# A change to a kernel

A Trainium2 kernel in Tile. Each change is traced through the code before it is run; then its result is given, and at the end why.

## The reference

~~~python
import numpy as np
import jax
import jax.numpy as jnp
def _softmax(x, axis=-1):
    return jax.nn.softmax(x, axis=axis)
def _gelu(x):
    return jax.nn.gelu(x, approximate=True)
def _silu(x):
    return jax.nn.silu(x)
def _sigmoid(x):
    return jax.nn.sigmoid(x)
def _layernorm(x, axis=-1, eps=1e-05):
    m = jnp.mean(x, axis=axis, keepdims=True)
    v = jnp.var(x, axis=axis, keepdims=True)
    return (x - m) / jnp.sqrt(v + eps)
def _scatter_add(tgt, idx, src, axis=0):
    return tgt.at[idx].add(src)
def _segment_sum(src, seg, n):
    return jax.ops.segment_sum(src, seg, n)
kernel_name = 'mk_prb_d1_jaxref_r4_58ec1c'
def setup_inputs(seed: int=0):
    np.random.seed(seed)
    _w = jnp.asarray
    def _L0_attn_setup():
        import jax, jax.numpy as jnp
        import numpy as np
        NUM_HEADS = 16
        D_MODEL = 256
        HEAD_DIM = D_MODEL // NUM_HEADS
        EPS = 1e-06
        def _feature_map(x):
            return jax.nn.elu(x) + 1.0
        key = jax.random.key(seed)
        ks = jax.random.split(key, 9)
        B, S, D = (4, 2048, D_MODEL)
        scale = 1.0 / np.sqrt(D)
        inputs_q = jax.random.normal(ks[0], (B, S, D), dtype=jnp.float32)
        Wq = jax.random.normal(ks[1], (D, D), dtype=jnp.float32) * scale
        Wk = jax.random.normal(ks[2], (D, D), dtype=jnp.float32) * scale
        Wv = jax.random.normal(ks[3], (D, D), dtype=jnp.float32) * scale
        Wo = jax.random.normal(ks[4], (D, D), dtype=jnp.float32) * scale
        bq = jnp.zeros((D,), jnp.float32)
        bk = jnp.zeros((D,), jnp.float32)
        bv = jnp.zeros((D,), jnp.float32)
        bo = jnp.zeros((D,), jnp.float32)
        return {'inputs_q': inputs_q, 'Wq': Wq, 'bq': bq, 'Wk': Wk, 'bk': bk, 'Wv': Wv, 'bv': bv, 'Wo': Wo, 'bo': bo}
    _L0_attn_in = _L0_attn_setup()
    def _L0_ffn_setup():
        import jax, jax.numpy as jnp
        import numpy as np
        MODEL_DIM = 256
        HIDDEN = 512
        NUM_GROUPS = 2
        EXPERTS_PER_GP = 4
        NUM_EXPERTS = NUM_GROUPS * EXPERTS_PER_GP
        TOP_K = 2
        B, T = (2, 512)
        def _swiglu(x):
            a, b = jnp.split(x, 2, axis=-1)
            return jax.nn.silu(a) * b
        key = jax.random.key(seed)
        ks = jax.random.split(key, 7)
        s = 0.02
        return {'x': jax.random.normal(ks[0], (B, T, MODEL_DIM), jnp.float32), 'w_in': jax.random.normal(ks[1], (HIDDEN * 2, MODEL_DIM), jnp.float32) * s, 'w_out': jax.random.normal(ks[2], (MODEL_DIM, HIDDEN), jnp.float32) * s, 'w1': jax.random.normal(ks[3], (HIDDEN * 2, MODEL_DIM), jnp.float32) * s, 'w2': jax.random.normal(ks[4], (NUM_EXPERTS, MODEL_DIM, HIDDEN), jnp.float32) * s, 'wg': jax.random.normal(ks[5], (NUM_GROUPS, MODEL_DIM), jnp.float32) * s, 'we': jax.random.normal(ks[6], (NUM_EXPERTS, MODEL_DIM), jnp.float32) * s, 'gb': jnp.zeros((NUM_GROUPS,), jnp.float32), 'eb': jnp.zeros((NUM_EXPERTS,), jnp.float32)}
    _L0_ffn_in = _L0_ffn_setup()
    _d = {'L0_attn_inputs_q': _L0_attn_in['inputs_q'], 'L0_attn_Wq': _L0_attn_in['Wq'], 'L0_attn_bq': _L0_attn_in['bq'], 'L0_attn_Wk': _L0_attn_in['Wk'], 'L0_attn_bk': _L0_attn_in['bk'], 'L0_attn_Wv': _L0_attn_in['Wv'], 'L0_attn_bv': _L0_attn_in['bv'], 'L0_attn_Wo': _L0_attn_in['Wo'], 'L0_attn_bo': _L0_attn_in['bo'], 'L0_ffn_w_in': _L0_ffn_in['w_in'], 'L0_ffn_w_out': _L0_ffn_in['w_out'], 'L0_ffn_w1': _L0_ffn_in['w1'], 'L0_ffn_w2': _L0_ffn_in['w2'], 'L0_ffn_wg': _L0_ffn_in['wg'], 'L0_ffn_we': _L0_ffn_in['we'], 'L0_ffn_gb': _L0_ffn_in['gb'], 'L0_ffn_eb': _L0_ffn_in['eb']}
    _x0 = _d['L0_attn_inputs_q']
    _d['L0_attn_inputs_q'] = jax.random.normal(jax.random.fold_in(jax.random.key(seed), 1), (16, 512, 256), dtype=_x0.dtype)
    del _x0
    return _d
def reference(L0_attn_inputs_q, L0_attn_Wq, L0_attn_bq, L0_attn_Wk, L0_attn_bk, L0_attn_Wv, L0_attn_bv, L0_attn_Wo, L0_attn_bo, L0_ffn_w_in, L0_ffn_w_out, L0_ffn_w1, L0_ffn_w2, L0_ffn_wg, L0_ffn_we, L0_ffn_gb, L0_ffn_eb):
    def _L0_attn_ref(inputs_q, Wq, bq, Wk, bk, Wv, bv, Wo, bo):
        import jax, jax.numpy as jnp
        import numpy as np
        NUM_HEADS = 16
        D_MODEL = 256
        HEAD_DIM = D_MODEL // NUM_HEADS
        EPS = 1e-06
        def _feature_map(x):
            return jax.nn.elu(x) + 1.0
        B, S, D = inputs_q.shape
        H, Dh = (NUM_HEADS, HEAD_DIM)
        q = (inputs_q @ Wq + bq).reshape(B, S, H, Dh)
        k = (inputs_q @ Wk + bk).reshape(B, S, H, Dh)
        v = (inputs_q @ Wv + bv).reshape(B, S, H, Dh)
        q = _feature_map(q)
        k = _feature_map(k)
        kv = jnp.einsum('bkhd,bkhm->bhdm', k, v)
        out = jnp.einsum('bqhd,bhdm->bqhm', q, kv)
        normalizer = jnp.einsum('bqhd,bkhd->bqh', q, k)
        normalizer = jnp.maximum(normalizer, EPS)
        out = out / normalizer[..., None]
        out = out.reshape(B, S, D)
        return out @ Wo + bo
    def _L0_ffn_ref(x, w_in, w_out, w1, w2, wg, we, gb, eb):
        import jax, jax.numpy as jnp
        import numpy as np
        MODEL_DIM = 256
        HIDDEN = 512
        NUM_GROUPS = 2
        EXPERTS_PER_GP = 4
        NUM_EXPERTS = NUM_GROUPS * EXPERTS_PER_GP
        TOP_K = 2
        B, T = (2, 512)
        def _swiglu(x):
            a, b = jnp.split(x, 2, axis=-1)
            return jax.nn.silu(a) * b
        Bs, Ts, C = x.shape
        S = Bs * Ts
        flat = x.reshape(S, C)
        shared = _swiglu(flat @ w_in.T) @ w_out.T
        g_probs = jax.nn.softmax(flat @ wg.T + gb, axis=-1)
        g_idx = jnp.argmax(g_probs, axis=-1)
        e_logits = flat @ we.T + eb
        egid = jnp.arange(NUM_EXPERTS) // EXPERTS_PER_GP
        masked = jnp.where(g_idx[:, None] == egid[None, :], e_logits, -jnp.inf)
        e_probs = jax.nn.softmax(masked, axis=-1)
        g_prob = jnp.take_along_axis(g_probs, g_idx[:, None], axis=1)
        p_expert = e_probs * g_prob
        topv, topi = jax.lax.top_k(p_expert, TOP_K)
        w_se = jnp.zeros((S, NUM_EXPERTS), x.dtype).at[jnp.arange(S)[:, None], topi].add(topv)
        h = _swiglu(flat @ w1.T)
        routed = jnp.zeros_like(shared)
        for e in range(NUM_EXPERTS):
            routed = routed + h * w_se[:, e:e + 1] @ w2[e].T
        return (shared + routed).reshape(Bs, Ts, C)
    x = L0_attn_inputs_q
    xn = _layernorm(x, axis=-1)
    x = x + _L0_attn_ref(xn, L0_attn_Wq, L0_attn_bq, L0_attn_Wk, L0_attn_bk, L0_attn_Wv, L0_attn_bv, L0_attn_Wo, L0_attn_bo) + _L0_ffn_ref(xn, L0_ffn_w_in, L0_ffn_w_out, L0_ffn_w1, L0_ffn_w2, L0_ffn_wg, L0_ffn_we, L0_ffn_gb, L0_ffn_eb)
    return x
_drawn_inputs = setup_inputs
def setup_inputs(seed=0):
    import zlib
    import numpy as np
    out = dict(_drawn_inputs(seed))
    spreads = {'L0_attn_bq': (0.0, 2.0),
     'L0_attn_bk': (0.0, 2.0),
     'L0_attn_bv': (0.0, 0.8),
     'L0_attn_bo': (0.0, 0.8),
     'L0_ffn_gb': (0.0, 0.8),
     'L0_ffn_eb': (0.0, 0.8)}
    factors = {'L0_attn_Wq': 55.32,
     'L0_attn_Wk': 28.52,
     'L0_ffn_w1': 8.0,
     'L0_ffn_w2': 8.0,
     'L0_ffn_wg': 8.0,
     'L0_ffn_we': 8.0,
     'L0_attn_Wv': 8.0,
     'L0_attn_Wo': 5.575,
     'L0_ffn_w_in': 8.0,
     'L0_ffn_w_out': 8.0}
    for name, (base, spread) in spreads.items():
        noise = np.random.default_rng([zlib.crc32(name.encode()), seed]).standard_normal(out[name].shape)
        drawn = base * np.exp(spread * noise) if base else spread * noise
        out[name] = jnp.asarray(drawn.astype(out[name].dtype))
    for name, factor in factors.items():
        out[name] = (out[name] * factor).astype(out[name].dtype)
    return out
~~~

## The kernel

This version passes the check below. Parts that the changes do not touch are left out, as marked.

~~~python
import itertools
from contextlib import ExitStack, nullcontext
import concourse.bass as bass
import concourse.tile as tile
from concourse import mybir
from concourse._compat import with_exitstack
from concourse.bass import ts
from concourse.masks import make_identity
FP = mybir.dt.float32
AF = mybir.ActivationFunctionType
ALU = mybir.AluOpType
AX = mybir.AxisListType
P = 128
LN_EPS = 1e-5
ATT_EPS = 1e-6
@with_exitstack
def block_kernel(
    ctx: ExitStack,
    tc: tile.TileContext,
    x: bass.AP,
    wq: bass.AP,
    wk: bass.AP,
    wv: bass.AP,
    wo: bass.AP,
    bq: bass.AP,
    bk: bass.AP,
    bv: bass.AP,
    bo: bass.AP,
    w_in: bass.AP,
    w1: bass.AP,
    w_out: bass.AP,
    w2: bass.AP,
    wg: bass.AP,
    we: bass.AP,
    gb: bass.AP,
    eb: bass.AP,
    out: bass.AP,
):
    nc = tc.nc
    B, S, D = x.shape
    G = wg.shape[1]
    E = we.shape[1]
    EG = E // G
    HID = w_out.shape[0]
    DH = 16
    KD = D // P
    KH = HID // P
    NT = S // P
    assert G == 2 and EG == 4 and D == 256 and S == 512
    PAIRS = [(g * EG + i, g * EG + i + d) for g in range(G) for d in range(1, EG) for i in range(EG - d)]
    NP = len(PAIRS)
    GP = NP // G
    TT = B * NT
    TILES = TT + NP - 1
    LINE = [0, 1, 2, 3, 0, 2, 1, 3]
    SPOT = [0, 1, 2, 4, 6, 3]
    NL = len(LINE)
    BASE = D + 2
    ROW = HID + BASE
    SURE, STEP = 67, 4
    AHEAD = 3
    TR = 5
    LIST = TT * P
    WORDS = 8
    FREE = 2 * LIST
    const = ctx.enter_context(tc.tile_pool(name="const", bufs=1))
    wp = ctx.enter_context(tc.tile_pool(name="weights", bufs=1))
    keep = ctx.enter_context(tc.tile_pool(name="keep", bufs=1))
    work = ctx.enter_context(tc.tile_pool(name="work", bufs=2))
    one = ctx.enter_context(tc.tile_pool(name="one", bufs=1))
    small = ctx.enter_context(tc.tile_pool(name="small", bufs=2))
    dram = ctx.enter_context(tc.tile_pool(name="dram", bufs=1, space=bass.MemoryType.DRAM))
    ps_mm = ctx.enter_context(tc.tile_pool(name="ps_mm", bufs=6, space=bass.MemoryType.PSUM))
    ps_y = ctx.enter_context(tc.tile_pool(name="ps_y", bufs=2, space=bass.MemoryType.PSUM))
    U32 = mybir.dt.uint32
    h_d = dram.tile([TT * P, ROW], FP, name="h_d")
    lists_d = dram.tile([NP * TT + TILES - TT + 1, P * WORDS], U32, name="lists_d")
    xn_d = [dram.tile([S, D], FP, name=f"xn_d_{i}") for i in range(2)]
    q_d = [dram.tile([S, D], FP, name=f"q_d_{i}") for i in range(2)]
    out_rows = out.rearrange("b s d -> (b s) d")
    x_all, kk_all, qq_all, xn_all = (
        keep.tile([P, 2, NT, D], FP, name=f"{n}_all") for n in ("x", "kk", "qq", "xn")
    )
    hs_all = keep.tile([P, KH, S], FP, name="hs_all")
    def load_x(b, pieces=1):
        xt = x_all[:, b % 2]
        n = NT // pieces
        for i in range(pieces):
            tc.keep_in_program_order(nc.sync.dma_start(
                out=xt[:, ts(i, n), :], in_=x[b, ts(i, n * P), :].rearrange("(t p) d -> p t d", p=P)
            ))
        return xt
    Q = 32
    NQ = P // Q
    def by_quadrant(a):
        return a.rearrange("p (q c i) -> p c q i", q=NQ, i=Q)
    eps_sb = const.tile([P, 1], FP)
    nc.gpsimd.memset(eps_sb, LN_EPS)
    ident = const.tile([P, P], FP)
    make_identity(nc, ident)
    xs = {0: load_x(0, NT)}
    KR = D + E + G
    wkr_sb = wp.tile([P, KD, KR], FP)
    w2_sb = wp.tile([P, KH, G * NL * D], FP)
    LATE = G * NL - 4
    def spare(i, n=1):
        first = (LATE + 2 * (i % 2)) * D
        return w2_sb[:, i // 2, first : first + n * HID]
    nc.scalar.dma_start(out=wkr_sb[:, :, D : D + E], in_=we.rearrange("(p c) e -> p c e", p=P))
    nc.scalar.dma_start(out=wkr_sb[:, :, D + E : KR], in_=wg.rearrange("(p c) e -> p c e", p=P))
    nc.scalar.dma_start(out=wkr_sb[:, :, 0:D], in_=wk.rearrange("(p c) f -> p c f", p=P))
    root = const.tile([P, 1], FP)
# ... lines 113 to 115 left out
    bkr_sb = const.tile([P, KR], FP)
# ... lines 117 to 119 left out
    bq_sb = const.tile([P, D], FP)
    nc.gpsimd.dma_start(out=bq_sb, in_=bq.partition_broadcast(P))
    bv_sb = const.tile([P, KD], FP)
# ... lines 123 to 126 left out
    bo_sb = const.tile([P, D], FP)
# ... lines 128 to 130 left out
    SEVEN = 7
    w1_in = [spare(i) for i in range(SEVEN)]
    win_sb = wp.tile([P, SEVEN, HID], FP)
# ... lines 134 to 139 left out
        rows = w.rearrange("(p c) f -> p c f", p=P)
# ... lines 141 to 143 left out
    wv_sb = wp.tile([P, KD, D], FP)
# ... lines 145 to 149 left out
    wo_sb = wp.tile([P, KD, D], FP)
# ... lines 151 to 154 left out
    wout_sb = wp.tile([P, KH, D], FP)
    nc.sync.dma_start(out=wout_sb, in_=w_out.rearrange("(c p) d -> p c d", p=P))
    def load_expert(i):
        W = HID // NQ
        for q in range(NQ):
            tc.keep_in_program_order(nc.sync.dma_start(
                out=w2_sb[ts(q, Q), :, ts(i, D)],
                in_=w2[ts(q, W), i // NL * EG + LINE[i % NL], :].rearrange("(c j) d -> j c d", j=Q),
            ))
    ones = const.tile([P, P], FP)
    nc.gpsimd.memset(ones, 1.0)
    headmask = const.tile([P, P], FP)
# ... lines 167 to 174 left out
    BF = mybir.dt.bfloat16
    ones_bf = const.tile([P, P], BF)
    nc.gpsimd.memset(ones_bf, 1.0)
    before = const.tile([P, P], BF)
# ... lines 179 to 182 left out
    place = const.tile([P, NT * G, EG], FP)
    for j in range(EG):
        nc.gpsimd.memset(place[:, :, j : j + 1], float(j))
    ids = const.tile([P, TT], U32)
    nc.gpsimd.iota(ids, pattern=[[P, TT]], base=0, channel_multiplier=1)
    lists_at = const.tile([P, NP], FP)
    nc.gpsimd.iota(lists_at, pattern=[[LIST, NP]], base=0, channel_multiplier=0,
                   allow_small_or_imprecise_dtypes=True)
    row = const.tile([P, 1], FP)
    nc.gpsimd.iota(row, pattern=[[0, 1]], base=0, channel_multiplier=P,
                   allow_small_or_imprecise_dtypes=True)
    first_slot = const.tile([P, TR], FP)
    nc.gpsimd.iota(first_slot, pattern=[[P, TR]], base=0, channel_multiplier=TR * P,
                   allow_small_or_imprecise_dtypes=True)
    steps = const.tile([P, NP], FP)
# ... lines 198 to 200 left out
    hot = keep.tile([P, TT, NP], BF)
    ahead_of = keep.tile([P, TT + 1, NP], BF)
    nc.gpsimd.memset(ahead_of[:, 0, :], 0.0)
    last_xn, last_copy = [], []
    def turn(to, rows, tag, b, parts):
        blocks = work.tile([P, S // Q, KD * Q], FP, tag="blocks", name=f"{tag}_{b}")
        for q in range(NQ):
            nc.sync.dma_start(
                out=blocks[ts(q, Q)],
                in_=rows[:, ts(q, KD * Q)].rearrange("(n j) m -> j n m", j=Q),
            )
        def place():
            return nc.vector.transpose(
                to.rearrange("p c (n j) -> p n c j", j=Q),
                blocks.rearrange(f"p n {parts} -> p n c i", i=Q),
            )
        return place
    def normalize(b):
        xt = xs[b]
        st = small.tile([P, NT, 6], FP, tag="st", name=f"st_{b}")
        mv = small.tile([P, NT, 2], FP, tag="mv", name=f"mv_{b}")
        sd = small.tile([P, NT], FP, tag="sd", name=f"sd_{b}")
        rs = small.tile([P, NT], FP, tag="rs", name=f"rs_{b}")
# ... lines 224 to 240 left out
        xnT = work.tile([P, KD, S], FP, tag="xnT", name=f"xnT_{b}")
# ... lines 242 to 244 left out
    def first():
        pin = tc.keep_in_program_order
        stats = []
        for b in range(2):
            stats.append([
                small.tile([P, NT, n], FP, tag=tag, name=f"{tag}_{b}")
# ... lines 251 to 253 left out
        lg = small.tile([P, NT, E + G], FP, tag="lg", name="lg_0")
        xnT = [work.tile([P, KD, S], FP, tag="xnT", name=f"xnT_{b}") for b in range(2)]
        pks, pqs = [], []
        def measure(b, t):
            st, mv, _, _ = stats[b]
            pin(nc.vector.bn_stats(out=st[:, t, :], in_=xs[b][:, t, :]))
            pin(nc.vector.bn_aggr(out=mv[:, t, :], in_=st[:, t, :]))
        def scale(b, t, n):
            _, mv, sd, rs = stats[b]
            pin(nc.scalar.activation(sd[:, t : t + n, 0], mv[:, t : t + n, 1], AF.Sqrt, bias=eps_sb))
            pin(nc.vector.reciprocal(rs[:, t : t + n], sd[:, t : t + n]))
            for i in range(t, t + n):
                last_xn[:] = [pin(nc.vector.tensor_scalar(
                    xn_all[:, b, i, :], xs[b][:, i, :], mv[:, i, 0:1], rs[:, i], ALU.subtract, ALU.mult
                ))]
        def place(b, t):
            pt = ps_mm.tile([P, KD, P], FP, tag="mm", name=f"pt_{b}_{t}")
            for c in range(KD):
                pin(nc.tensor.transpose(
                    pt[:, c, :], xn_all[:, b, t, :].rearrange("p (m c) -> p c m", c=KD)[:, c], ident
                ))
            last_copy[:] = [pin(nc.scalar.copy(xnT[b][:, :, ts(t, P)], pt))]
        def times(to, t, w):
            for k in range(KD):
                pin(nc.tensor.matmul(
                    to, lhsT=xnT[0][:, k, ts(t, P)], rhs=w[:, k, :], start=(k == 0), stop=(k == KD - 1)
                ))
        def keys(t):
            pks.append(ps_mm.tile([P, KR], FP, tag="mm", name=f"pk_0_{t}"))
            times(pks[t], t, wkr_sb)
        def queries(t):
            if t % 2 == 0:
                pqs.append(ps_y.tile([P, 2, D], FP, tag="py", name=f"pq_0_{t}"))
            times(pqs[-1][:, t % 2, :], t, wq_sb)
        def keep(t):
            pin(nc.vector.tensor_tensor(kk[:, t, :], pks[t][:, 0:D], bkr_sb[:, 0:D], ALU.add))
            pin(nc.vector.tensor_tensor(lg[:, t, :], pks[t][:, D:KR], bkr_sb[:, D:KR], ALU.add))
# ... lines 291 to 301 left out
        for t in range(2):
            keep(t)
        for t in range(NT):
            measure(1, t)
        for t in range(2, NT):
            keep(t)
        scale(1, 0, NT)
        for t in range(NT):
            place(1, t)
        for i, pq in enumerate(pqs):
            nc.vector.tensor_tensor(
                qq[:, 2 * i : 2 * i + 2, :], pq, bq_sb.unsqueeze(1).to_broadcast([P, 2, D]), ALU.add
            )
        return xnT, (qq, kk, lg)
    def residual(b):
        res = work.tile([P, NT, BASE], FP, tag="res", name=f"res_{b}")
        xt = xs.pop(b)
        for t in range(NT):
            nc.gpsimd.tensor_tensor(res[:, t, 0:D], xt[:, t, :], bo_sb, ALU.add)
        return res
    def feature_map(b, y, tag):
        low = one.tile([P, NT, D], FP, tag="low", name=f"{tag}_{b}")
        if tag == "km":
            nc.vector.tensor_scalar(low, y, 0.0, None, ALU.min)
            nc.scalar.activation(low, low, AF.Exp)
        else:
            nc.scalar.activation(low, y, AF.Relu, scale=-1.0)
            nc.scalar.activation(low, low, AF.Exp, scale=-1.0)
        return nc.vector.scalar_tensor_tensor(y, y, 0.0, low, ALU.max, ALU.add)
    def project(b, xnT):
        kk = kk_all[:, b % 2]
        qq = qq_all[:, b % 2]
        lg = small.tile([P, NT, E + G], FP, tag="lg", name=f"lg_{b}")
        for t in range(NT):
            pk = ps_mm.tile([P, KR], FP, tag="mm", name=f"pk_{b}_{t}")
# ... lines 337 to 344 left out
        for t2 in range(0, NT, 2):
            pq = ps_mm.tile([P, 2, D], FP, tag="mm", name=f"pq_{b}_{t2}")
# ... lines 347 to 357 left out
    def route(b, lg, res):
        def tl(n, tag):
            return small.tile([P, NT, n], FP, tag=tag, name=f"{tag}_{b}")
        def grouped(a):
            return a.rearrange("p t (g e) -> p t g e", g=G)
        def spread(a):
            return a.unsqueeze(3).to_broadcast([P, NT, G, EG])
# ... lines 365 to 385 left out
        nc.vector.tensor_tensor(
            grouped(pe), grouped(ex[:, :, 0:E]), spread(sm[:, :, 0:G]), ALU.mult
        )
        pf = pe.rearrange("p t (g e) -> p (t g) e", g=G)
        wins = small.tile([P, NT * G, EG], FP, tag="wins", name=f"wins_{b}")
        beats = small.tile([P, NT * G, EG - 1], FP, tag="beats", name=f"beats_{b}")
        nc.gpsimd.tensor_copy(wins, place)
        for s in range(1, EG):
            n = EG - s
# ... lines 395 to 399 left out
        sel = small.tile([P, NT * G, EG], FP, tag="sel", name=f"sel_{b}")
        nc.vector.scalar_tensor_tensor(
            sel, wins, EG - 2.5, gm.rearrange("p t g -> p (t g)").unsqueeze(2).to_broadcast([P, NT * G, EG]),
            ALU.is_ge, ALU.mult,
        )
        nc.vector.tensor_tensor(
            pe, pe, sm[:, :, G : G + 1].to_broadcast([P, NT, E]), ALU.mult
        )
        mine = hot[:, ts(b, NT), :]
        marks = mine.rearrange("p t (g c) -> p (t g) c", g=G)
        parts = small.tile([P, 2, NT * G, GP], FP, tag="parts", name=f"parts_{b}")
        c = 0
        for d in range(1, EG):
            n = EG - d
            nc.vector.tensor_tensor(
                marks[:, :, c : c + n], sel[:, :, 0:n], sel[:, :, d:EG], ALU.mult
            )
            i, j = (0, 1) if d < EG - 1 else (1, 0)
            nc.vector.tensor_tensor(
                parts[:, i, :, c : c + n], marks[:, :, c : c + n], pf[:, :, 0:n], ALU.mult
            )
            nc.vector.tensor_tensor(
                parts[:, j, :, c : c + n], marks[:, :, c : c + n], pf[:, :, d:EG], ALU.mult
            )
            c += n
        for i in range(2):
            nc.vector.tensor_reduce(
                res[:, :, D + i : D + i + 1],
                parts[:, i].rearrange("p (t g) c -> p t (g c)", g=G), AX.X, ALU.add,
            )
        for t in range(b * NT, (b + 1) * NT):
            nc.gpsimd.tensor_tensor(ahead_of[:, t + 1, :], ahead_of[:, t, :], hot[:, t, :], ALU.add)
    def clear_lists():
        free = work.tile([P, P * WORDS], U32, tag="blocks", name="free")
        nc.gpsimd.memset(free, FREE)
        R = lists_d.shape[0]
        for r in range(0, R, P):
            n = min(P, R - r)
            nc.sync.dma_start(out=lists_d[r : r + n, :], in_=free[0:n, :])
    entries = lists_d.rearrange("r (w o) -> (r w) o", o=1)
    def enlist(b):
        pr = ps_y.tile([P, NT, NP], FP, tag="py", name=f"pr_{b}")
        flat = pr.rearrange("p t c -> p (t c)")
        mine = hot[:, ts(b, NT), :]
        nc.tensor.matmul(flat, lhsT=before, rhs=mine.rearrange("p t c -> p (t c)"), start=True, stop=False)
        nc.tensor.matmul(
            flat, lhsT=ones_bf, rhs=ahead_of[:, ts(b, NT), :].rearrange("p t c -> p (t c)"),
            start=False, stop=True,
        )
        rk = small.tile([P, NT, NP], FP, tag="rk", name=f"rk_{b}")
        nc.vector.tensor_tensor(rk, pr, lists_at.unsqueeze(1).to_broadcast([P, NT, NP]), ALU.add)
        nc.vector.tensor_tensor(rk, rk, mine, ALU.mult)
        rf = small.tile([P, NT], FP, tag="rf", name=f"rf_{b}")
        nc.vector.tensor_reduce(rf, rk, AX.X, ALU.add)
        spot = small.tile([P, NT], U32, tag="spot", name=f"spot_{b}")
        nc.vector.tensor_scalar(spot, rf, float(WORDS), None, ALU.mult)
        for t in range(NT):
            put = nc.gpsimd.indirect_dma_start(
                out=entries,
                out_offset=bass.IndirectOffsetOnAxis(ap=spot[:, t : t + 1], axis=0),
                in_=ids[:, b * NT + t : b * NT + t + 1], in_offset=None,
            )
            tc.declare_no_dep(put.ins, group="lists", reason="every token has an entry of its own")
            tc.add_to_no_dep_group("lists", put.ins)
    def weight_sums(blocks, w12):
        w11, w21, w22, t1, t2, t3, t4 = blocks
        for to, p, m in ((t1, w12, w11), (t2, w22, t1), (t3, w22, w12), (t4, w21, t2)):
            tc.keep_in_program_order(nc.vector.tensor_tensor(to, p, m, ALU.subtract))
            yield
    def halves(xnT):
        return [[xnT[:, k, ts(m, S // 2)] for k in range(KD)] for m in range(2)]
    def token_sums(b, xnT):
        (x11, x12), (x21, x22) = halves(xnT)
        ss = one.tile([P, 4, S // 2], FP, tag="ss", name=f"ss_{b}")
        s1, s2, s3, s4 = (ss[:, i, :] for i in range(4))
        nc.vector.tensor_tensor(s1, x21, x22, ALU.add)
        nc.vector.tensor_tensor(s2, s1, x11, ALU.subtract)
        nc.vector.tensor_tensor(s3, x11, x21, ALU.subtract)
        nc.vector.tensor_tensor(s4, x12, s2, ALU.subtract)
        return [x11, x12, s4, x22, s1, s2, s3]
    def seven(name, product, view, room, done, then):
        tall, wide, lone = [None] * 2, [None] * 2, [None] * 2
        for u in range(2):
            tall[u], wide[u], lone[u] = (
                ps_mm.tile([P, HID], FP, tag="mm", name=f"{name}_{u}_{i}") for i in "twl"
# ... lines 485 to 489 left out
        )):
            to = lone[u] if i == 2 else wide[u] if i in (3, 5) else tall[u]
            product(to, u, i - 1, i in (1, 2, 5), i in (2, 3, 4))
            with tc.high_priority():
                if i == 1:
                    r1[u] = work.tile([P, HID], FP, tag="sa", name=f"r1_{name}_{u}")
# ... lines 496 to 509 left out
                elif i == 4:
                    sa = work.tile([P, HID], FP, tag="sa", name=f"sa_{name}_{u}")
# ... lines 512 to 515 left out
    def hidden_rows(b, xs7):
        rows = {}
        def product(to, u, i, start, stop):
            tc.keep_in_program_order(nc.tensor.matmul(
                to, lhsT=xs7[i][:, ts(u, P)], rhs=w1_in[W7[i]], start=start, stop=stop,
                skip_group_check=True,
            ))
        def room(u, half):
            rows[u, half] = work.tile([P, HID], FP, tag="hr", name=f"hr_{b}_{u}_{half}", bufs=4)
            return rows[u, half]
        def done(u, half, silu, product):
            nc.sync.dma_start(out=h_d[ts(b * NT + 2 * half + u, P), 0:HID], in_=rows[u, half])
        seven(f"phr_{b}", product, lambda a: a, room, done, lambda n: None)
    def hidden(b, xs7, then=lambda n: None):
        h = hs_all
        made = []
        def split(a):
            return a.rearrange("p (f j) -> p f j", f=2)
        def product(to, u, i, start, stop):
            for f in range(2):
                tc.keep_in_program_order(nc.tensor.matmul(
                    split(to)[:, f, :], lhsT=win_in[W7[i]][:, ts(2 * u + f, P)], rhs=xs7[i],
                    start=start and f == 0, stop=stop, skip_group_check=True,
                ))
        def room(u, half):
            return h[:, 2 * u : 2 * u + 2, ts(half, S // 2)]
        def done(u, half, silu, product):
            if half:
                made.append((silu, product))
        seven(f"phs_{b}", product, split, room, done, then)
        return h, made
    def first_rows(xnT):
        more = weight_sums(w1_in, w1_12)
        for t in range(NT):
            both = []
            for w in ((w1_in[0], w1_in[1]), (w1_12, w1_in[2])):
                ph = ps_mm.tile([P, HID], FP, tag="mm", name=f"phr_0_{t}_{len(both)}")
# ... lines 553 to 557 left out
            sa = work.tile([P, HID], FP, tag="sa", name=f"sa_hr_0_{t}")
            nc.scalar.activation(sa, both[0], AF.Silu)
            hr = work.tile([P, HID], FP, tag="hr", name=f"hr_0_{t}", bufs=4)
# ... lines 561 to 563 left out
    def first_hidden(xnT):
        more = weight_sums(win_in, win_12)
        for f in range(KH):
            both = []
            for w in ((win_in[0], win_in[1]), (win_12, win_in[2])):
                ph = ps_mm.tile([P, S], FP, tag="mm", name=f"phs_0_{f}_{len(both)}")
                for k in range(KD):
                    nc.tensor.matmul(
                        ph, lhsT=w[k][:, ts(f, P)], rhs=xnT[:, k, :], start=(k == 0), stop=(k == KD - 1)
                    )
                both.append(ph)
            sa = work.tile([P, S], FP, tag="sa", name=f"sa_hs_0_{f}")
            nc.scalar.activation(sa, both[0], AF.Silu)
            nc.vector.tensor_tensor(hs_all[:, f, :], both[1], sa, ALU.mult)
            next(more)
        return hs_all, None
    def key_sum(b, kk):
        k2 = one.tile([P, 2, D], FP, tag="k2", name=f"k2_{b}")
        nc.gpsimd.tensor_tensor(k2, kk[:, 0:2, :], kk[:, 2:4, :], ALU.add)
        nc.gpsimd.tensor_tensor(k2[:, 0, :], k2[:, 0, :], k2[:, 1, :], ALU.add)
        pks = ps_y.tile([P, D], FP, tag="py", name=f"pks_{b}")
        nc.tensor.matmul(pks, lhsT=ones, rhs=k2[:, 0, :], start=True, stop=True)
        ksb = work.tile([P, D], FP, tag="ksb", name=f"ksb_{b}")
        nc.vector.tensor_copy(ksb, pks)
        return ksb
    def summarize(b, xn, kk):
        pxk = ps_mm.tile([P, KD, D], FP, tag="mm", name=f"pxk_{b}")
        for c in range(KD):
            for t in range(NT):
                nc.tensor.matmul(
                    pxk[:, c, :], lhsT=xn[:, t, ts(c, P)], rhs=kk[:, t, :],
                    start=(t == 0), stop=(t == NT - 1),
                )
        xk = one.tile([P, KD, D], FP, tag="xk", name=f"xk_{b}")
        nc.scalar.copy(xk, pxk)
        return xk
    def small_sums(b, shape, name):
        if b + 2 >= B:
            return ps_y.tile(shape, FP, tag="py", name=f"{name}_{b}"), tc.keep_in_program_order
        return ps_mm.tile(shape, FP, tag="mm", name=f"{name}_{b}"), lambda step: step
    def values(b, xk, ksb):
        pvk, pin = small_sums(b, [P, KD, P], "pvk")
        for c in range(KD):
            for k in range(KD):
                pin(nc.tensor.matmul(
                    pvk[:, c, :], lhsT=wv_sb[:, k, ts(c, P)],
                    rhs=by_quadrant(xk[:, k, :])[:, c],
                    start=(k == 0), stop=(k == KD - 1),
                ))
        vk = one.tile([P, KD, P], FP, tag="vk", name=f"vk_{b}")
        with tc.high_priority():
            for c in range(KD):
                nc.vector.scalar_tensor_tensor(
                    vk[:, c, :].rearrange("p (q i) -> p q i", i=Q), by_quadrant(ksb)[:, c],
                    bv_sb[:, c : c + 1], pvk[:, c, :].rearrange("p (q i) -> p q i", i=Q),
                    ALU.mult, ALU.add,
                )
            nc.vector.tensor_tensor(
                vk, vk, headmask.unsqueeze(1).to_broadcast([P, KD, P]), ALU.mult
            )
        return vk
    def mix(b, vk):
        pm, pin = small_sums(b, [P, KD, D], "pm")
        for c in range(KD):
            pin(nc.tensor.matmul(
                pm[:, c, :], lhsT=vk[:, c, :], rhs=wo_sb[:, c, :], start=True, stop=True
            ))
        kvo = one.tile([P, KD, D], FP, tag="kvo", name=f"kvo_{b}")
        with tc.high_priority() if b + 2 >= B else nullcontext():
            nc.scalar.copy(kvo, pm)
        return kvo
    def attend(b, qq, ksb):
        H = D // DH
        qk = one.tile([P, NT, D], FP, tag="low", name=f"qk_{b}")
        nc.vector.tensor_tensor(qk, qq, ksb.unsqueeze(1).to_broadcast([P, NT, D]), ALU.mult)
        rz = small.tile([P, NT * H], FP, tag="rz", name=f"rz_{b}")
        nc.vector.tensor_reduce(
            rz, qk.rearrange("p t (h e) -> p (t h) e", e=DH), AX.X, ALU.add
        )
        nc.vector.tensor_scalar(rz, rz, ATT_EPS, None, ALU.max)
        nc.vector.reciprocal(rz, rz)
        nc.vector.tensor_tensor(
            qq.rearrange("p t (h e) -> p (t h) e", e=DH),
            qq.rearrange("p t (h e) -> p (t h) e", e=DH),
            rz.unsqueeze(2).to_broadcast([P, NT * H, DH]), ALU.mult,
        )
        nc.sync.dma_start(out=q_d[b % 2].rearrange("(t p) d -> p t d", p=P), in_=qq)
        qT = one.tile([P, KD, S], FP, tag="qT", name=f"qT_{b}")
        return qT, turn(qT, q_d[b % 2], "qb", b, "(c i)")
    def outputs(b, t, qT, kvo, hs):
        if b + 2 != B:
            po = ps_y.tile([P, D], FP, tag="py", name=f"po_{b}_{t}")
        else:
            po = ps_mm.tile([P, D], FP, tag="mm", name=f"po_{b}_{t}")
        parts = [(hs[:, f, ts(t, P)], wout_sb[:, f, :]) for f in range(KH)]
        parts += [(qT[:, c, ts(t, P)], kvo[:, c, :]) for c in range(KD)]
        if b + 2 == B:
            parts = parts[KH:] + parts[:KH]
        for i, (a, w) in enumerate(parts):
            nc.tensor.matmul(po, lhsT=a, rhs=w, start=(i == 0), stop=(i == len(parts) - 1))
        return po
    def gather(b, res, qT, kvo, hs, placed):
        for t in range(NT):
            po = outputs(b, t, qT, kvo, hs)
            with tc.issue_after(placed.ins) if placed and t > 1 else nullcontext():
                nc.vector.tensor_tensor(res[:, t, 0:D], po, res[:, t, 0:D], ALU.add)
            nc.sync.dma_start(out=h_d[ts(b * NT + t, P), HID:ROW], in_=res[:, t, :])
    def gather_last(b, res, qT, kvo, hs):
        pos = [ps_y.tile([P, 2, D], FP, tag="py", name=f"po_{b}_{i}") for i in range(NT // 2)]
        def add(parts, t, begin, end):
            for i, (a, w) in enumerate(parts):
                tc.keep_in_program_order(nc.tensor.matmul(
                    pos[t // 2][:, t % 2, :], lhsT=a, rhs=w, start=begin and i == 0 and t % 2 == 0,
                    stop=end and i == len(parts) - 1, skip_group_check=True,
                ))
        for t in range(NT):
            add([(qT[:, c, ts(t, P)], kvo[:, c, :]) for c in range(KD)], t, True, False)
        for t in range(NT):
            add([(hs[:, f, ts(t, P)], wout_sb[:, f, :]) for f in range(KH)], t, False, True)
        for i, po in enumerate(pos):
            to = res[:, 2 * i : 2 * i + 2, 0:D]
            with tc.high_priority():
                nc.vector.tensor_tensor(to, po, to, ALU.add)
            nc.sync.dma_start(
                out=h_d[ts(b * NT // 2 + i, 2 * P), HID:ROW].rearrange("(t p) h -> p t h", p=P),
                in_=res[:, 2 * i : 2 * i + 2, :],
            )
    def order():
        I32 = mybir.dt.int32
        pc = ps_y.tile([P, NP], FP, tag="py", name="pc")
        nc.tensor.matmul(pc, lhsT=ones_bf, rhs=ahead_of[:, TT, :], start=True, stop=True)
        pcs = keep.tile([P, NP], FP)
        nc.vector.tensor_copy(pcs, pc)
        ci = keep.tile([P, NP], I32)
        nc.vector.tensor_scalar(ci, pcs, float(P - 1), None, ALU.add)
        nc.vector.tensor_scalar(ci, ci, 7, 7, ALU.arith_shift_right, ALU.logical_shift_left)
        PAD = 8
        runs = [keep.tile([P, PAD + NP], FP, name=f"runs_{i}") for i in range(2)]
        for r in runs:
            nc.gpsimd.memset(r, 0.0)
        nc.vector.tensor_copy(runs[0][:, PAD:], ci)
        jump = keep.tile([P, NP], FP)
        nc.vector.tensor_scalar(jump, runs[0][:, PAD:], -1.0, float(LIST), ALU.mult, ALU.add)
        for i, d in enumerate((1, 2, 4, 8)):
            a, r = runs[i % 2], runs[(i + 1) % 2]
            nc.vector.tensor_tensor(r[:, PAD:], a[:, PAD:], a[:, PAD - d : PAD - d + NP], ALU.add)
        starts = runs[0][:, PAD - 1 : PAD - 1 + NP]
        at = keep.tile([P, TR, NP], FP)
        nc.vector.tensor_tensor(
            at, starts.unsqueeze(1).to_broadcast([P, TR, NP]),
            first_slot.unsqueeze(2).to_broadcast([P, TR, NP]), ALU.is_le,
        )
        nc.vector.tensor_tensor(
            at, steps.unsqueeze(1).to_broadcast([P, TR, NP]), at, ALU.mult
        )
        of = keep.tile([P, TR], FP)
        nc.vector.tensor_reduce(of, at, AX.X, ALU.add)
        where = keep.tile([P, TR], I32)
        nc.vector.tensor_copy(where, of)
        past = keep.tile([P, NP - 1], FP)
        nc.vector.tensor_scalar(past, starts[:, 1:], row, None, ALU.is_le)
        nc.vector.tensor_tensor(past, past, jump[:, 0 : NP - 1], ALU.mult)
        begin = keep.tile([P, 1], FP)
        nc.vector.tensor_reduce(begin, past, AX.X, ALU.add)
        part = keep.tile([P, 1], U32)
        nc.vector.tensor_scalar(part, begin, row, 1.0 / P, ALU.add, ALU.mult)
        got = work.tile([P, P * WORDS], U32, tag="blocks", name="got")
        nc.gpsimd.indirect_dma_start(
            out=got[0:TILES, :], out_offset=None, in_=lists_d,
            in_offset=bass.IndirectOffsetOnAxis(ap=part[0:TILES, :], axis=0),
        )
        tokens = keep.tile([P, P], FP)
        nc.vector.tensor_copy(
            tokens[0:TILES, :], got[0:TILES, :].rearrange("p (n w) -> p n w", w=WORDS)[:, :, 0]
        )
        yield
        pi = ps_y.tile([P, TILES], FP, tag="py", name="pi")
        nc.tensor.transpose(pi, tokens[0:TILES, :], ident[0:TILES, 0:TILES])
        filled = keep.tile([1, 1], I32)
        nc.vector.tensor_scalar(
            filled, runs[0][0:1, PAD + NP - 1 : PAD + NP], 1.0 / P, None, ALU.mult
        )
        source = keep.tile([P, TILES], U32)
        nc.vector.tensor_scalar(source, pi, float(TT * P - 1), None, ALU.min)
        goal = keep.tile([P, TILES], U32)
        nc.vector.tensor_copy(goal, pi)
        yield source, goal, where, filled
    regs = []
    rows_of = [a.rearrange("p a b c -> p (a b c)") for a in (qq_all, x_all, kk_all, xn_all)]
    class Tiles:
        def __init__(self, tiles, source, goal, where):
            self.tiles, self.source, self.goal, self.where = tiles, source, goal, where
            self.n = len(tiles)
        def rows(self):
            hg = rows_of[self.tiles[0] // 2 % len(rows_of)][:, 0 : 2 * ROW]
            self.hg = hg.rearrange("p (n r) -> p n r", n=2)
            for j, i in enumerate(self.tiles):
                nc.gpsimd.indirect_dma_start(
                    out=self.hg[:, j], out_offset=None, in_=h_d,
                    in_offset=bass.IndirectOffsetOnAxis(ap=self.source[:, i : i + 1], axis=0),
                )
            return self
        def turn(self, after=(None, None)):
            n, W = self.n, HID // NQ
            behind = [(lambda i=i: tc.issue_after(i.ins)) if i else nullcontext for i in after]
            self.hT = work.tile([P, KH, 2 * P], FP, tag="xnT", name=f"hT_{self.tiles[0]}")
            to = self.hT.rearrange("p c (n a j) -> p n c a j", n=2, a=NQ)[:, 0:n]
            near = 1
            there = work.tile([P, NQ - near, 2, W], FP, tag="blocks", name=f"hb_{self.tiles[0]}")
            for a in range(near, NQ):
                for q in range(NQ):
                    with behind[0]():
                        nc.scalar.copy(
                            there[ts(q, Q), a - near, 0:n, :], self.hg[ts(a, Q), 0:n, ts(q, W)]
                        )
            for a in range(near):
                for q in range(NQ):
                    with behind[1]():
                        nc.vector.transpose(
                            to[ts(q, Q), :, :, a, :],
                            self.hg[ts(a, Q), 0:n, ts(q, W)].rearrange("p n (c i) -> p n c i", i=Q),
                        )
            for a in range(near, NQ):
                with behind[1]():
                    nc.vector.transpose(
                        to[:, :, :, a, :],
                        there[:, a - near, 0:n, :].rearrange("p n (c i) -> p n c i", i=Q),
                    )
            return self
        def sums(self):
            for j, i in enumerate(self.tiles):
                if i % TR == 0:
                    _, regs[:] = nc.values_load_multi_w_load_instructions(
                        self.where[i // TR : i // TR + 1, :], engines=[mybir.EngineType.PE],
                        min_val=0, max_val=(G * NL - 2) * D,
                        skip_runtime_bounds_check_because="a sum of steps up to one of the pairs, whatever the counts",
                    )
                py = ps_mm.tile([P, 2, D], FP, tag="mm", name=f"py_{i}")
                for f in range(KH):
                    nc.tensor.matmul(
                        py.rearrange("p j d -> p (j d)"), lhsT=self.hT[:, f, ts(j, P)],
                        rhs=w2_sb[:, f, bass.ds(regs[i % TR], 2 * D)],
                        start=(f == 0), stop=(f == KH - 1),
                    )
                base = self.hg[:, j, HID:ROW]
                y = work.tile([P, D], FP, tag="y", name=f"y_{i}", bufs=4)
                nc.vector.scalar_tensor_tensor(
                    y, py[:, 0, :], base[:, D : D + 1], base[:, 0:D], ALU.mult, ALU.add
                )
                nc.vector.scalar_tensor_tensor(
                    y, py[:, 1, :], base[:, D + 1 : D + 2], y, ALU.mult, ALU.add
                )
                stored = nc.gpsimd.indirect_dma_start(
                    out=out_rows,
                    out_offset=bass.IndirectOffsetOnAxis(ap=self.goal[:, i : i + 1], axis=0),
                    in_=y, in_offset=None, bounds_check=TT * P - 1, oob_is_err=False,
                )
                tc.declare_no_dep(stored.ins, group="out", reason="no two tiles write to the same row")
                tc.add_to_no_dep_group("out", stored.ins)
    def front(b, xnT):
        res = residual(b)
        qq, kk, lg = project(b, xnT)
        route(b, lg, res)
        return res, qq, kk
    waiting = list(range(G * NL))
    first_xnT, (qq, kk, lg) = first()
    normed = {b: (xn_all[:, b], first_xnT[b], None) for b in range(2)}
    feature_map(0, kk, "km")
    with tc.issue_after(feature_map(0, qq, "qm").ins):
        res = residual(0)
    route(0, lg, res)
    fronts = {0: (res, qq, kk)}
    queries = {}
    xs[2] = load_x(2)
    clear_lists()
    for b in range(B):
        xn, xnT, _ = normed.pop(b)
        res, qq, kk = fronts.pop(b)
        if b + 1 < B:
            fronts[b + 1] = front(b + 1, normed[b + 1][1])
        if b + 2 == B:
            nc.sync.dma_start(
                out=h_d[ts(b + 1, S), HID:ROW].rearrange("(t p) h -> p t h", p=P), in_=fronts[b + 1][0]
            )
        if b + 1 == B:
            sums7 = token_sums(b, xnT)
            hidden_rows(b, sums7)
            for e in waiting:
                load_expert(e)
            tiles = [Tiles(list(range(i, min(i + 2, SURE))), *lists) for i in range(0, SURE, 2)]
        xk = summarize(b, xn, kk)
        if b == 0:
            sums = key_sum(0, kk)
            queries[0] = attend(0, qq, sums)
        if b + 2 < B:
            normed[b + 2] = normalize(b + 2)
        if b + 3 < B:
            xs[b + 3] = load_x(b + 3)
        if b == 0:
            first_rows(xnT)
        elif b + 1 < B:
            sums7 = token_sums(b, xnT)
            hidden_rows(b, sums7)
        ksb, (qT, turned) = sums, queries.pop(b)
        turned()
        if b + 1 < B:
            sums = key_sum(b + 1, fronts[b + 1][2])
            queries[b + 1] = attend(b + 1, fronts[b + 1][1], sums)
        if b == 0:
            enlist(0)
        if b + 1 < B:
            enlist(b + 1)
        if b + 1 == B:
            for w in tiles[:AHEAD]:
                w.rows()
        if b + 2 < B:
            hs, made = hidden(b, sums7) if b else first_hidden(xnT)
            kvo = mix(b, values(b, xk, ksb))
        else:
            def then(n):
                if n == 2:
                    made_of["vk"] = values(b, xk, ksb)
                if n == 8:
                    made_of["kvo"] = mix(b, made_of["vk"])
# ... lines 888 to 890 left out
        if b + 1 == B:
            for i, w in enumerate(tiles[: AHEAD - 1]):
                w.turn(made[i])
            gather_last(b, res, qT, kvo, hs)
        else:
            if b + 2 == B:
                steps_of_order = order()
                next(steps_of_order)
            gather(b, res, qT, kvo, hs, normed[b + 2][2]() if b + 2 < B else None)
            if b + 2 == B:
                *lists, filled = next(steps_of_order)
        for e in [e for e in waiting[:2] if e < LATE]:
            load_expert(waiting.pop(0))
    n = nc.values_load(
        filled, min_val=TT, max_val=TILES,
        skip_runtime_bounds_check_because="whole tiles for all tokens, a part of a tile more for a pair",
    )
    for w in tiles[: AHEAD - 1]:
        w.rows()
    for g, w in enumerate(tiles):
        if g + AHEAD < len(tiles):
            tiles[g + AHEAD].rows()
        if g + AHEAD - 1 < len(tiles):
            tiles[g + AHEAD - 1].turn()
        if g == 0:
            tiles[AHEAD - 1].rows()
        w.sums()
    def rest(i):
        if i < TILES:
            with tc.If(n > i):
                more = [
                    Tiles(list(range(j, min(j + 2, TILES))), *lists)
                    for j in range(i, min(i + STEP, TILES), 2)
                ]
                for w in more:
                    w.rows().turn()
                for w in more:
                    w.sums()
                rest(i + STEP)
    rest(SURE)
def kernel(**inputs):
    import numpy as np
    import concourse.bacc as bacc
    from concourse.bass_utils import run_bass_kernel_spmd
    attn = {k[len("L0_attn_"):]: np.asarray(v) for k, v in inputs.items() if k.startswith("L0_attn_")}
    ffn = {k[len("L0_ffn_"):]: np.asarray(v) for k, v in inputs.items() if k.startswith("L0_ffn_")}
    x = attn["inputs_q"]
    given = {
# ... lines 939 to 947 left out
    for name, a in given.items():
        a = np.ascontiguousarray(a)
        arrays[f"in_{name}"] = a
        aps[name] = nc.dram_tensor(
            f"in_{name}", a.shape, mybir.dt.from_np(a.dtype), kind="ExternalInput"
        ).ap()
    aps["out"] = nc.dram_tensor("out_0", x.shape, mybir.dt.from_np(x.dtype), kind="ExternalOutput").ap()
    with tile.TileContext(nc) as tc:
# ... lines 956 to 959 left out
~~~

## The check

Each version is built for the chip and then run in the instruction-level simulator with its race detector on. The run must end, and the outputs must be finite and agree with the reference within bounds. A version can fail by a data race, a semaphore race, a deadlock, NaN or inf, wrong values, a read of memory that it has not written, or a refusal by the build. The simulator fills memory that was never written with NaN and refuses most reads of bytes that still belong to an earlier tile. Tile gives a tile its slot at its first write; tiles of one tag take their slots in the order in which the code first writes them, while other ready work may be reordered; a deadlock over slots is found when the kernel is built. The race detector takes semaphore waits and drains, with what follows from them, as order. Queue order serves between TensorE's matmuls and transposes, except in the row-tile case below; on another engine it does not order a compute instruction's write after an earlier compute instruction's read, whatever the distance. It also counts as data races, when nothing orders them, two engines on one PSUM bank and 32-partition quadrant, reads included; two matmuls from different row tiles of one tiling mode into one bank and quadrant; and two Pool instructions in which different Q7 cores both read or both write the same 16 partitions, the cores being counted from each operand's start partition. A wait on an engine's compute instruction covers its earlier compute instructions. Most reads of SBUF or PSUM bytes last written under another tensor's name are refused, padding included.

## Change 1, to the kernel above

~~~diff
--- before.py
+++ after.py
@@ -56,7 +56,9 @@
     SPOT = [0, 1, 2, 4, 6, 3]
     NL = len(LINE)
     BASE = D + 2
-    ROW = HID + BASE
+    ROW = 3 * BASE
+    TAIL = 2 * BASE
+    assert TAIL >= HID
     SURE, STEP = 67, 4
     AHEAD = 3
     TR = 5
@@ -667,7 +669,7 @@
             po = outputs(b, t, qT, kvo, hs)
             with tc.issue_after(placed.ins) if placed and t > 1 else nullcontext():
                 nc.vector.tensor_tensor(res[:, t, 0:D], po, res[:, t, 0:D], ALU.add)
-            nc.sync.dma_start(out=h_d[ts(b * NT + t, P), HID:ROW], in_=res[:, t, :])
+            nc.sync.dma_start(out=h_d[ts(b * NT + t, P), TAIL:ROW], in_=res[:, t, :])
     def gather_last(b, res, qT, kvo, hs):
         pos = [ps_y.tile([P, 2, D], FP, tag="py", name=f"po_{b}_{i}") for i in range(NT // 2)]
         def add(parts, t, begin, end):
@@ -685,7 +687,7 @@
             with tc.high_priority():
                 nc.vector.tensor_tensor(to, po, to, ALU.add)
             nc.sync.dma_start(
-                out=h_d[ts(b * NT // 2 + i, 2 * P), HID:ROW].rearrange("(t p) h -> p t h", p=P),
+                out=h_d[ts(b * NT // 2 + i, 2 * P), TAIL:ROW].rearrange("(t p) h -> p t h", p=P),
                 in_=res[:, 2 * i : 2 * i + 2, :],
             )
     def order():
@@ -750,6 +752,7 @@
         yield source, goal, where, filled
     regs = []
     rows_of = [a.rearrange("p a b c -> p (a b c)") for a in (qq_all, x_all, kk_all, xn_all)]
+    rows_of.append(hs_all.rearrange("p a b -> p (a b)"))
     class Tiles:
         def __init__(self, tiles, source, goal, where):
             self.tiles, self.source, self.goal, self.where = tiles, source, goal, where
@@ -763,6 +766,13 @@
                     in_offset=bass.IndirectOffsetOnAxis(ap=self.source[:, i : i + 1], axis=0),
                 )
             return self
+        def bases(self):
+            for j, i in enumerate(self.tiles):
+                nc.gpsimd.indirect_dma_start(
+                    out=self.hg[:, j, TAIL:ROW], out_offset=None,
+                    in_=h_d.rearrange("r (a w) -> (r a) w", a=3),
+                    in_offset=bass.IndirectOffsetOnAxis(ap=tails[:, i : i + 1], axis=0),
+                )
         def turn(self, after=(None, None)):
             n, W = self.n, HID // NQ
             behind = [(lambda i=i: tc.issue_after(i.ins)) if i else nullcontext for i in after]
@@ -805,7 +815,7 @@
                         rhs=w2_sb[:, f, bass.ds(regs[i % TR], 2 * D)],
                         start=(f == 0), stop=(f == KH - 1),
                     )
-                base = self.hg[:, j, HID:ROW]
+                base = self.hg[:, j, TAIL:ROW]
                 y = work.tile([P, D], FP, tag="y", name=f"y_{i}", bufs=4)
                 nc.vector.scalar_tensor_tensor(
                     y, py[:, 0, :], base[:, D : D + 1], base[:, 0:D], ALU.mult, ALU.add
@@ -835,7 +845,6 @@
     fronts = {0: (res, qq, kk)}
     queries = {}
     xs[2] = load_x(2)
-    clear_lists()
     for b in range(B):
         xn, xnT, _ = normed.pop(b)
         res, qq, kk = fronts.pop(b)
@@ -843,7 +852,7 @@
             fronts[b + 1] = front(b + 1, normed[b + 1][1])
         if b + 2 == B:
             nc.sync.dma_start(
-                out=h_d[ts(b + 1, S), HID:ROW].rearrange("(t p) h -> p t h", p=P), in_=fronts[b + 1][0]
+                out=h_d[ts(b + 1, S), TAIL:ROW].rearrange("(t p) h -> p t h", p=P), in_=fronts[b + 1][0]
             )
         if b + 1 == B:
             sums7 = token_sums(b, xnT)
@@ -851,6 +860,8 @@
             for e in waiting:
                 load_expert(e)
             tiles = [Tiles(list(range(i, min(i + 2, SURE))), *lists) for i in range(0, SURE, 2)]
+            tails = keep.tile([P, 2 * AHEAD], U32)
+            nc.vector.tensor_scalar(tails, lists[0][:, 0 : 2 * AHEAD], 3.0, 2.0, ALU.mult, ALU.add)
         xk = summarize(b, xn, kk)
         if b == 0:
             sums = key_sum(0, kk)
@@ -869,15 +880,17 @@
         if b + 1 < B:
             sums = key_sum(b + 1, fronts[b + 1][2])
             queries[b + 1] = attend(b + 1, fronts[b + 1][1], sums)
-        if b == 0:
-            enlist(0)
-        if b + 1 < B:
+        if 0 < b < B - 1:
             enlist(b + 1)
         if b + 1 == B:
             for w in tiles[:AHEAD]:
                 w.rows()
         if b + 2 < B:
             hs, made = hidden(b, sums7) if b else first_hidden(xnT)
+            if b == 0:
+                clear_lists()
+            elif b < 3:
+                enlist(b - 1)
             kvo = mix(b, values(b, xk, ksb))
         else:
             def then(n):
@@ -905,15 +918,17 @@
         filled, min_val=TT, max_val=TILES,
         skip_runtime_bounds_check_because="whole tiles for all tokens, a part of a tile more for a pair",
     )
-    for w in tiles[: AHEAD - 1]:
+    EARLY = len(rows_of) - 1
+    for w in tiles[AHEAD:EARLY]:
         w.rows()
     for g, w in enumerate(tiles):
-        if g + AHEAD < len(tiles):
-            tiles[g + AHEAD].rows()
+        if g + EARLY < len(tiles):
+            tiles[g + EARLY].rows()
         if g + AHEAD - 1 < len(tiles):
             tiles[g + AHEAD - 1].turn()
         if g == 0:
-            tiles[AHEAD - 1].rows()
+            for v in tiles[:AHEAD]:
+                v.bases()
         w.sums()
     def rest(i):
         if i < TILES:
~~~

### Trace

1. The hunks in order.
 - `ROW = 3 * BASE`, `TAIL = 2 * BASE`: BASE = 258, so ROW goes from 770 to 774 and the tail starts at 516 instead of 512. `h_d` becomes [8192, 774].
 - `gather`, `gather_last` and the early store at `b + 2 == B`: the tail goes to columns 516:774.
 - `rows_of` gains a fifth area, `hs_all`.
 - New `bases`: an indirect load of `hg[:, j, 516:774]` through an `(r a) w` view of `h_d`, indexed by `tails`.
 - `sums`: the base is read from 516:774.
 - `clear_lists` moves into b = 0 after `first_hidden`, and the `enlist` calls move; pool tag "blocks", DRAM `lists_d`.
 - `tails`, a [P, 6] U32 tile in `keep`, is computed on VectorE.
 - The tail loop uses EARLY = 4, drops the second `rows()` of tiles 0 to 2 and calls `bases()` at g = 0.

2. Do the sizes fit? `hg` takes `0 : 2 * ROW` = 1548 elements. The four older areas hold 2·4·256 = 2048 per partition and `hs_all` holds 4·512 = 2048. All five contain it. SBUF growth is the 24-byte `tails`, too small to need a total.

3. Does `bases` address the right bytes? Token r maps to view row 3r + 2, which starts at 774r + 516 and is 258 long: exactly columns 516:774 of row r. `tails` is `lists[0] * 3.0 + 2.0`; the largest value is 3·8191 + 2 = 24575, below 2^24 and so exact in fp32, and the view has 24576 rows. Operands are SBUF on VectorE and DRAM to SBUF on the Pool queue, both legal. Six columns serve tiles 0 to 5, the tokens of `tiles[:AHEAD]`. `source` was yielded in b = 14, before `tails` reads it in b = 15.

4. Are the bases fresh before `sums`? For the first three pairs `bases` comes at g = 0 after `gather_last`, whose stores to `h_d` precede it in code, so Tile's dependency puts a wait there. `w.sums()` follows. Later pairs call `rows()` after `gather_last` and get the whole row then. `turn` reads only `ts(q, W)`, columns 0:512, disjoint from what `bases` writes. This part holds.

5. Does the five-area rotation overwrite live data? The pairs 0, 1, 2, 3, 4 use qq, x, kk, xn, hs. Pair 3 is loaded after the block loop, and pair 4 (`hs_all`) at g = 0, after the matmuls in `gather_last` that read `hs`. At g = 1 pair 5 goes back to qq, whose pair 0 was consumed by `sums` at g = 0. In the middle, at g = 20, pair 24 takes the area of pair 19, summed at g = 19. Last, at g = 29 pair 33 follows pair 28. The accesses are to tiles Tile tracks, so reuse waits for readers.

6. Are all lists filled after the clear? In b = 0 there is `clear_lists()` and no `enlist`. In b = 1 come `enlist(2)` and then `enlist(0)`; in b = 2, `enlist(3)` and `enlist(1)`; from b = 3 to 14, `enlist(b + 1)`, the last being 15. All sixteen appear once and precede `order()`. The puts share the group "lists", but the clearing stores are outside it, so they remain ordered before the puts. Ranks depend on `ahead_of`, which `route` fills in block order. Fine.

7. Can `free` deadlock on "blocks", which has two slots? At b = 0 the order is `qb_0`, seemingly a turn from `normalize(2)` (partly left out), `qb_1`, then `free`. `turned()` frees `qb_0`; `qb_1` lives into b = 1. So `free` would need the `normalize(2)` blocks released, by `normed[b + 2][2]()` in `gather(0)`, which stands after `clear_lists` in the code. That transpose is a VectorE instruction without a printed pin. It needs the old xnT slot, freed by matmuls of `first_rows` and `first_hidden`, and nothing that `free` produces. It is ready work that may run earlier, so no printed cycle exists. The left-out lines of `normalize` keep this from being absolute.

8. Who writes every byte that `rows()` reads? The call has `in_=h_d` with whole rows as the unit, out to `self.hg[:, j]`, 774 columns. Writers of `h_d`:
 - `hidden_rows`: `h_d[ts(...), 0:HID]`, columns 0:512.
 - `gather`, `gather_last` and the store at `b + 2 == B`: `TAIL:ROW`, columns 516:774.
 - `first_rows` for block 0 is partly left out, but its `hr` is [P, HID], 512 wide, and the diff does not touch it.
 
 Columns 512, 513, 514 and 515 have no writer, in any of the 8192 rows. Before the change, 0:512 and 512:770 met without a gap. `assert TAIL >= HID` admits the gap instead of closing it.

9. Does the gap matter if nobody computes on it? `turn` stops at 511 and `base` starts at 516, so its NaN cannot enter a matmul, `y` or `out`. Wrong values therefore do not follow. But the first `rows()` at b = 15 issues an indirect DMA that reads these four words of 128 token rows, for tile 0 already. That is a read of DRAM that the kernel has never written. The existing store of `fronts[b + 1][0]` into the tail of the last block points the same way: it fills that tail solely so that the early `rows()` finds written bytes there, since the real values come later. The gap has no such filling store. No schedule avoids it, since no instruction writes those words.

10. Weighing. Addressing, list filling, area rotation and base freshness close; the "blocks" reuse leaves a small possibility of a build deadlock resting on left-out lines. The certain fault is the gather of columns 512:516 of `h_d`, met at the first `rows()` in the last block whatever the schedule. It is a read of never-written memory by nature, although its NaN would stay out of the output; the remaining chance of passing lies in the check ignoring a plain copy of unused words. The forecast is a refusal at that gather.

Verdict before the run: it reads memory that it has not written, or goes out of bounds (chance of passing: 22 in 100).

### Result

The version produced NaN or inf.

~~~text
NonfiniteError: h_d_81 has 512 nan elements, 0.516795865633075% of the runs that the gather moves
~~~

## Trying a fix

Step 8 of the trace found this. The 512 nan elements of `h_d_81` are 128 gathered rows times the unwritten columns 512 to 515, and 4/774 is the printed 0.516795865633075%. Every such word needs a finite value stored before the first `rows()`.

~~~diff
--- before.py
+++ after.py
@@ -846,4 +846,10 @@
     queries = {}
     xs[2] = load_x(2)
+    PER = P // (TAIL - HID)
+    for i in range(TT // PER):
+        nc.sync.dma_start(
+            out=h_d[ts(i, PER * P), HID:TAIL].rearrange("(n p) c -> p n c", p=P),
+            in_=ones.rearrange("p (n c) -> p n c", c=TAIL - HID),
+        )
     for b in range(B):
         xn, xnT, _ = normed.pop(b)
~~~

PER is 32, so two stores of 32 times 128 rows cover all 8192 rows, with 32 times 4 words from the existing `ones`. No tile or slot is added, and the columns overlap no other writer. The stores precede every gather in code, so it waits for them. What remains is a second fault that the NaN stop hid, such as a race around `bases` or the moved lists; the trace found none there. Chance of passing: 85 in 100.

The patched version passed the check.

The run confirms that the two stores give every gathered word a value in time, and that no second fault was hidden; the patched version was not run on a chip. The patch removes the read of words never written, and keeps the padded row, `bases` and the moved lists. It changes no result, since nothing computes on those words; what it meets is the check's rule on unwritten memory. It costs two more stores and leaves `assert TAIL >= HID` as it was. The four columns could instead have been stored with the hidden rows, by widening the `hr` tiles and writing the added columns too (not run).

## Why change 1 failed

The deciding rule comes from the check: memory that was never written is filled with NaN, and a gather that moves such bytes is reported even where nothing computes on them. Before the change these lines were protected because the hidden part and the tail met at `HID`, so that the stores between them covered the whole row.

By the code only the checker objects: `turn` reads columns 0:512 and `sums` reads 516:774, so the four words reach no result on a chip (not run).

The trace in hindsight. The cause was right, but the report took another form. Step 8 decided it, by listing the writers of `h_d`; step 9 placed the fault at the first `rows()`, before any use of the words.

Step 10, "a refusal at that gather", missed the form: the run reports nan elements that the gather moves, as a `NonfiniteError`. Step 9, "the real values come later", is false for two columns: `route` has already put the two weights into `res` before the early store; only the sums come later.

The doubt of step 7, a slot deadlock on "blocks", rested on left-out lines of `normalize`. It is settled for the build: the failing version already got as far as a run, and the patched version passed with `clear_lists` in the same place.

To carry over. When a row layout is padded so that its tail starts at a multiple of some width, list the columns each store writes and check that they cover every column that a whole-row gather moves, including words that no later instruction uses.
